# A change to a kernel

A Trainium2 kernel in raw Bass. Each change is traced through the code before it is run; then its result is given, and at the end why.

## The inputs

From the reference program:

~~~python
kernel_name = 'mk_decoder_preln_d1_seqx_r2_f2cef7'
~~~

The reference program's inputs, by name, type and shape:

~~~text
x: float32 [8, 224, 512]
ctx_1024: float32 [8, 750, 512]
mask_1x1xSxS2_fk0: float32 [1, 1, 224, 750]
L0_attn_qkv_w: float32 [1536, 512]
L0_attn_proj_w: float32 [512, 512]
L0_attn_proj_b: float32 [512]
L0_attn_curvature: float32 [1, 4, 1, 1]
L0_xattn_Wq: float32 [512, 512]
L0_xattn_bq: float32 [512]
L0_xattn_Wk: float32 [512, 512]
L0_xattn_bk: float32 [512]
L0_xattn_Wv: float32 [512, 512]
L0_xattn_bv: float32 [512]
L0_xattn_Wo: float32 [512, 512]
L0_xattn_bo: float32 [512]
L0_ffn_w_q: float32 [512, 2048]
L0_ffn_bn_gamma: float32 [2048]
L0_ffn_bn_beta: float32 [2048]
L0_ffn_keys: float32 [8, 128, 2, 128]
L0_ffn_down_embed: float32 [16384, 512]
L0_ffn_up_embed: float32 [16384, 512]
~~~

## The kernel

This version passes the check below. Parts that the changes do not touch are left out, as marked.

~~~python
from contextlib import ExitStack
import concourse.bass as bass
from concourse import mybir
F32 = mybir.dt.float32
U32 = mybir.dt.uint32
ALU = mybir.AluOpType
ACT = mybir.ActivationFunctionType
AX_X = mybir.AxisListType.X
B, S, D = 8, 224, 512
SC = 750
H, HD = 16, 32
N_SDPA, N_HYP, N_COS = 6, 4, 6
# ... lines 13 to 64 left out
def build_attention(nc, a, x2_dram):
    with ExitStack() as ctx:
# ... lines 67 to 263 left out
        def _(pe):
# ... lines 265 to 318 left out
            def front(b, q, place):
                if b is None:
                    return
                for stage, part in FRONT_PE.get((q, place), ()):
# ... lines 323 to 351 left out
            def project(out, w, t, kc):
                mm = nc.tensor.matmul(out[0:TT, :], act_t[:, kc, t * TT:(t + 1) * TT], w[:, kc, :],
                                      start=(kc == 0), stop=(kc == KC - 1))
                if kc == KC - 1:
                    mm.then_inc(proj_done.sem, 1)
# ... lines 357 to 367 left out
            def cross_out(prev, t):
# ... lines 369 to 373 left out
                for kc in range(KC):
                    project(ps_y, w_o, t, kc)
# ... lines 376 to 449 left out
            def middle(b, prev):
# ... lines 451 to 486 left out
                for t in range(NT):
                    pe.wait_ge(act_ready.sem, act_ready.at(b, t + 1))
                    for kc in range(KC):
                        project(bank[t], w_proj, t, kc)
# ... lines 491 to 526 left out
            for q in range(NQ):
                for place in range(4):
                    for stage, part in FRONT_PE.get((q, place), ()):
# ... lines 530 to 550 left out
        def _(dve):
# ... lines 552 to 617 left out
            def front(b, q, place):
                if b is None:
                    return
                for stage, part in FRONT_DVE.get((q, place), ()):
# ... lines 622 to 1015 left out
NTF = TOK // P
QC = 4
QN = TOK // QC
# ... lines 1019 to 1022 left out
SPT = TOP // HU
NV = NTF * SPT
# ... lines 1025 to 1029 left out
def build_experts(nc, a, out, x2_dram, acc, xn_all, xn_t, ident):
    with ExitStack() as ctx:
# ... lines 1032 to 1042 left out
        stats = sb("stats", [P, QC, 6])
# ... lines 1044 to 1065 left out
        soft = sb("soft", [P, NTF, TOP])
        soft_sum = sb("soft_sum", [P, NTF])
        idx_next = sb("idx_next", [P, PICK], U32)
        gate_next = sb("gate_next", [P, PICK])
        idx = sb("idx", [P, PICK], U32)
        gate = sb("gate", [P, PICK])
        hidden = sb("hidden", [P, 2, HU])
        active = sb("active", [P, 2, HU])
        weight = sb("weight", [P, 2, HU])
        diag = sb("diag", [P, TOP, P])
        ps_q = [psum(f"ps_q{i}", [P, 512]) for i in range(QC)]
        ps_m = [psum(f"ps_m{i}", [P, 512]) for i in range(2)]
        ps_out = [psum(f"ps_out{i}", [P, 512]) for i in range(2)]
        x2_in = [sem(f"x2_in{g}") for g in range(NTF // 2)]
        ident_made = sem("ident_made")
        row_var_ready = sem("row_var_ready")
        row_rstd_made = sem("row_rstd_made")
        row_bias_made = sem("row_bias_made")
        row_rstd_ready = sem("row_rstd_ready")
        xn_even = sem("xn_even")
        xn_odd = sem("xn_odd")
        xn_turned = sem("xn_turned")
        xn_t_ready = sem("xn_t_ready")
        small_in = sem("small_in")
        iota_ready = sem("iota_ready")
        w_loaded = [sem(f"w_loaded{s}") for s in range(2)]
        q_done = sem("q_done")
        bn_var = sem("bn_var")
        bn_std = sem("bn_std")
        affine_ready = sem("affine_ready")
        q_ready = sem("q_ready")
        sims_made = sem("sims_made")
        searched = sem("searched")
        soft_in = sem("soft_in")
        soft_out = sem("soft_out")
        idx_ready = sem("idx_ready")
        idx_here = sem("idx_here")
        rows_in = [sem(f"rows_in{g}") for g in range(RING)]
        rows_used = sem("rows_used")
        hidden_ready = sem("hidden_ready")
        active_ready = sem("active_ready")
        weight_ready = sem("weight_ready")
        diag_ready = sem("diag_ready")
        acc_done = sem("acc_done")
        out_stored = sem("out_stored")
        passed_dve = sem("passed_dve")
        passed_pool = sem("passed_pool")
        def nth(head, half):
            return 2 * head + half
        def uses(slot):
            return (NV - 1 - slot) // RING + 1
        def q_bank(head, half, c):
            if head == 0 and half == 1:
                return (ps_out[0], ps_out[1], ps_q[0], ps_q[1])[c]
            return ps_q[c]
        def piece_of(n0, n1):
            n = n1 - n0
            pair = q_t[:, 0:n * TOP * TOP].rearrange("p (t x y) -> p t x y", x=TOP, y=TOP)
            match = q_t[:, 0:2 * n * TOP * TOP].rearrange("p (s t k j) -> p s t k j", s=2, k=TOP, j=TOP)
            return pair, match
        def chunk_tiles(c):
            return -(-QN * (c + 1) // P)
        def group(g):
            return range(g * TPB, min(NTF, (g + 1) * TPB))
        PE_STEPS = {k: [] for k in range(40)}
        DVE_STEPS = {k: [] for k in range(40)}
        for half, (p0, m0) in enumerate(((0, 12), (12, 23))):
            for i in range(2 * QC):
                PE_STEPS[p0 + i].append(("project", half, i))
            for c in range(QC):
                DVE_STEPS[p0 + 2 * c + 3].append(("count", half, c))
            DVE_STEPS[p0 + 10].append(("affine", half, 0))
            for g in range(NG):
                PE_STEPS[m0 + g].append(("match", half, g))
                DVE_STEPS[m0 + g + 2].append(("search", half, g))
        for k, part in ((32, 0), (33, 1), (34, 2), (35, 3)):
            DVE_STEPS[k].append(("pairs", 0, part))
        for k, part in ((36, 0), (36, 1), (37, 2), (38, 3), (39, 4)):
            DVE_STEPS[k].append(("choice", 0, part))
        ACT_STEPS = {9: [("root", 0, 0)], 10: [("affine", 0, 0)], 21: [("root", 1, 0)], 22: [("affine", 1, 0)],
# ... lines 1146 to 1158 stand in the diff
            if h + 2 < HF and v >= NV - LEAD:
                found.append((h + 2, v - NV + LEAD))
            return found
        def two_before(h, t):
            return (h, t - 2) if t >= 2 else (h - 1, NTF - 2 + t)
        def run_heads(steps, unit, finish):
            for h in range(HF):
                for v in range(NV):
                    def step():
                        for head, k in steps_in(h, v):
                            steps(head, k)
                    unit(h, v // SPT, v % SPT, step)
            finish()
        block = ctx.enter_context(nc.Block())
        @block.sync
        def _(sp):
            x2_v = x2_dram.rearrange("(n p) d -> p n d", p=P)
            def x2_group(g):
                n = slice(2 * g, 2 * g + 2)
                sp.dma_start(acc[:, n, :], x2_v[:, n, :]).then_inc(x2_in[g], 16)
            w_v = a["ffn_wq"].rearrange("(c p) (f n) -> f p c n", p=P, n=KD)
            k_v = a["keys_t"].rearrange("p (f n) -> f p n", n=NK)
            def block_in(head, half):
                f = head + half * HF
                src = w_v[bass.ds(f, 1)].rearrange("o p c n -> (o p) c n")
                sp.dma_start(w_q[:, half], src).then_inc(w_loaded[half], 16)
                src = k_v[bass.ds(f, 1)].rearrange("o p n -> (o p) n")
                sp.dma_start(keys[:, half], src).then_inc(w_loaded[half], 16)
            for g in range(3):
                x2_group(g)
            block_in(0, 0)
            for g in range(3, NTF // 2):
                x2_group(g)
            sp.dma_start(gamma[:], a["gamma"]).then_inc(small_in, 16)
            sp.dma_start(beta[:], a["beta"]).then_inc(small_in, 16)
            block_in(0, 1)
            for h in range(HF - 1):
                for half in range(2):
                    sp.wait_ge(sims_made, NG * nth(h, half) + NG)
                    block_in(h + 1, half)
            for t in range(NTF):
                sp.wait_ge(acc_done, NTF * (HF - 1) + t + 1 + 2)
                sp.dma_start(out.rearrange("b s d -> (b s) d")[t * P:(t + 1) * P, :], acc[:, t, :])\
                    .then_inc(out_stored, 16)
            sp.wait_ge(out_stored, 16 * NTF)
        @block.gpsimd
        def _(pool):
            nc.gpsimd.memset(ident[:], 0.0)
            nc.gpsimd.memset(minus_half[:], -0.5).then_inc(ident_made, 1)
            pool.wait_ge(ident_made, 1)
            nc.gpsimd.affine_select(out=ident[:], in_=ident[:], compare_op=ALU.not_equal, fill=1.0, base=0,
                                    pattern=[[-1, P]], channel_multiplier=1).then_inc(ident_made, 1)
            nc.gpsimd.iota(eight[:], [[1, TOP]], channel_multiplier=0, allow_small_or_imprecise_dtypes=True)\
                .then_inc(iota_ready, 1)
            for g in range(NTF // 2):
                n = slice(2 * g, 2 * g + 2)
                pool.wait_ge(row_var_ready, g + 1)
                nc.gpsimd.tensor_tensor(row_rstd[:, n], row_var[:, n], minus_half[:], ALU.pow)\
                    .then_inc(row_rstd_made, 1)
                pool.wait_ge(row_rstd_made, g + 1)
                nc.gpsimd.tensor_tensor(row_bias[:, n], row_mean[:, n, 0], row_rstd[:, n], ALU.mult)\
                    .then_inc(row_bias_made, 1)
                pool.wait_ge(row_bias_made, g + 1)
                nc.gpsimd.tensor_scalar(row_bias[:, n], row_bias[:, n], -1.0, None, ALU.mult)\
                    .then_inc(row_rstd_ready, 1)
            table = a["experts"]
            for h in range(HF):
                for v in range(NV):
                    if h == 0 and v in (0, SPT * FIRST_TILES):
                        pool.wait_ge(idx_ready, 1 if v == 0 else 2)
                        pool.sem_inc(passed_pool, 1)
                    if h >= 1 and v == 0:
                        pool.wait_ge(idx_ready, h + 2)
                        pool.sem_inc(passed_pool, 1)
                    if h >= 1 and v % (NV // 2) == 0:
                        part = slice(v // (NV // 2) * PICK // 2, (v // (NV // 2) + 1) * PICK // 2)
                        nc.gpsimd.tensor_copy(idx[:, part], idx_next[:, part]).then_inc(idx_here, 1)
                        pool.wait_ge(idx_here, 2 * (h - 1) + v // (NV // 2) + 1)
                    last = v - RING if v >= RING else v + (NV - 1 - v) // RING * RING - NV
                    pool.wait_ge(rows_used, NV * h + last + 1 + RING)
                    pool.sem_inc(passed_pool, 1)
                    for k in range(HU):
                        e = v * HU + k
                        pool.indirect_dma_start(rows[:, v % RING, k, :], None, table[:, :],
                                                bass.IndirectOffsetOnAxis(ap=idx[:, e:e + 1], axis=0))\
                            .then_inc(rows_in[v % RING], 16)
        @block.tensor
        def _(pe):
            def project(head, half, i):
                n, c, part = nth(head, half), i // 2, i % 2
                if i == 0:
                    pe.wait_ge(w_loaded[half], 32 * head + 32)
                if part == 0:
                    if n == 0:
                        pe.wait_ge(xn_t_ready, chunk_tiles(c))
                    elif n == 1 and c < 2:
                        pe.wait_ge(xn_t_ready, NTF)
                    elif n == 1:
                        pe.wait_ge(q_ready, c - 1)
                    elif n == 2:
                        pe.wait_ge(q_ready, 2 * QC)
                    else:
                        pe.wait_ge(q_ready, QC * (n - 1) + c + 1)
                for kc in (2 * part, 2 * part + 1):
                    mm = nc.tensor.matmul(q_bank(head, half, c)[:, 0:QN], w_q[:, half, kc, :], xn_t[:, kc, c * QN:(c + 1) * QN],
                                          start=(kc == 0), stop=(kc == KC - 1))
                if part == 1:
                    mm.then_inc(q_done, 1)
            def match_keys(head, half, g):
                n = nth(head, half)
                pe.wait_ge(q_ready, QC * n + -(-P * TPB * (g + 1) // QN))
                if n >= 1 or g >= 2:
                    pe.wait_ge(searched, NG * n + g - 1)
                for i in group(g):
                    mm = nc.tensor.matmul(ps_m[g % 2][:, (i % TPB) * NK:(i % TPB + 1) * NK],
                                          q_t[:, i * P:(i + 1) * P], keys[:, half, :], start=True, stop=True)
# ... lines 1275 to 1280 stand in the diff
                step()
                if s == 0:
                    pe.wait_ge(acc_done, NTF * h + t + 1)
                for k in range(HU):
                    pe.wait_ge(diag_ready, HU * (NV * h + v) + k + 1)
                    mm = nc.tensor.matmul(ps_out[t % 2][:], diag[:, HU * (v % ND) + k, :], rows[:, v % RING, k, D:],
                                          start=(s == 0 and k == 0), stop=(s == SPT - 1 and k == HU - 1))
                mm.then_inc(rows_used, 1)
            def turn(n):
                if n % 2 == 0:
                    pe.wait_ge(xn_even, n // 2 + 1)
                else:
                    pe.wait_ge(xn_odd, n // 2 + 1)
                if n >= 2:
                    pe.wait_ge(xn_t_ready, n - 1)
                for c in range(KC):
                    mm = nc.tensor.transpose(ps_out[n % 2][:, c * P:(c + 1) * P], xn_all[:, n, c * P:(c + 1) * P],
                                             ident[:])
                mm.then_inc(xn_turned, 1)
            def first_head():
                pe.wait_ge(ident_made, 2)
                done = 0
                for c in range(QC):
                    for n in range(done, chunk_tiles(c)):
                        turn(n)
                    done = chunk_tiles(c)
                    for part in range(2):
                        project(0, 0, 2 * c + part)
                group_at = {1: (0, 1), 2: (2, 3), 3: (4, 5, 6)}
                for c in range(QC):
                    for part in range(2):
# ... lines 1312 to 1319 stand in the diff
        @block.vector
        def _(dve):
            def count(head, half, c):
                dve.wait_ge(q_done, QC * nth(head, half) + c + 1)
                nc.vector.bn_stats(stats[:, c, :], q_bank(head, half, c)[:, 0:QN])
                if c == QC - 1:
                    nc.vector.drain()
                    nc.vector.bn_aggr(mean_var[:], stats[:].rearrange("p c n -> p (c n)"))
                    nc.vector.drain()
                    nc.vector.tensor_scalar(var_eps[:], mean_var[:, 1:2], BN_EPS, None, ALU.add).then_inc(bn_var, 1)
            def affine(head, half):
                f = head + half * HF
                dve.wait_ge(bn_std, nth(head, half) + 1)
                nc.vector.reciprocal(rstd[:], std[:])
                nc.vector.drain()
                nc.vector.tensor_tensor(scale[:], rstd[:], gamma[:, bass.ds(f, 1)], ALU.mult)
                nc.vector.drain()
                nc.vector.tensor_tensor(shift[:], mean_var[:, 0:1], scale[:], ALU.mult)
                nc.vector.drain()
                nc.vector.tensor_tensor(shift[:], beta[:, bass.ds(f, 1)], shift[:], ALU.subtract)\
                    .then_inc(affine_ready, 1)
            def search(head, half, g):
                dve.wait_ge(sims_made, NG * nth(head, half) + g + 1)
                dve.sem_inc(passed_dve, 1)
                def sims(i):
                    return ps_m[g % 2][:, (i % TPB) * NK:(i % TPB + 1) * NK]
                for i in group(g):
                    nc.vector.max(best[:, half, i, :], sims(i))
                nc.vector.drain()
                for i in group(g):
                    last = nc.vector.max_index(best_at[:, half, i, :], best[:, half, i, :], sims(i))
                last.then_inc(searched, 1)
            def pairs(head, part, n0=0, n1=NTF):
                nc.vector.drain()
                pair = piece_of(n0, n1)[0]
                flat = pair.rearrange("p t x y -> p t (x y)")
                n = slice(n0, n1)
                if part == 0:
                    nc.vector.tensor_tensor(pair, spread(best[:, 0, n], 3, TOP), spread(best[:, 1, n], 2, TOP), ALU.add)
                    nc.vector.tensor_copy(best_at_f[:, :, n], best_at[:, :, n])
                elif part == 1:
                    for t in range(n0, n1):
                        nc.vector.max(top[:, t, :], flat[:, t - n0])
                else:
                    if part == 2:
                        nc.vector.tensor_tensor(soft[:, n], top[:, n], spread(top[:, n, 0], 2, TOP), ALU.subtract)\
                            .then_inc(soft_in, 1)
                    for t in range(n0, n1)[(part - 2) * (n1 - n0) // 2:(part - 1) * (n1 - n0) // 2]:
                        nc.vector.max_index(at[:, t, :], top[:, t, :], flat[:, t - n0])
            def choice(head, part, n0=0, n1=NTF):
                nc.vector.drain()
                match = piece_of(n0, n1)[1]
                picks = slice(n0 * TOP, n1 * TOP)
                if part == 0:
                    flat = at[:, n0:n1].rearrange("p t k -> p (t k)")
                    nc.vector.tensor_scalar(at_xy[:, 0, picks], flat, 3, None, ALU.logical_shift_right)
                    nc.vector.tensor_scalar(at_xy[:, 1, picks], flat, TOP - 1, None, ALU.bitwise_and)
                    nc.vector.drain()
                    nc.vector.tensor_copy(at_f[:, :, picks], at_xy[:, :, picks])
                elif part == 1:
                    for s in range(2):
                        nc.vector.tensor_tensor(match[:, s].rearrange("p t k j -> p (t k) j"),
                                                spread(at_f[:, s, picks], 2, TOP),
                                                spread(eight[:], 1, (n1 - n0) * TOP), ALU.is_equal)
                elif part == 2:
                    for s in range(2):
                        nc.vector.tensor_tensor(match[:, s], match[:, s], spread(best_at_f[:, s, n0:n1], 2, TOP),
                                                ALU.mult)
                elif part == 3:
                    for s in range(2):
                        nc.vector.tensor_reduce(chosen[:, s, picks], match[:, s].rearrange("p t k j -> p (t k) j"),
                                                AX_X, ALU.add)
                else:
                    picked, gates = (idx, gate) if head == 0 else (idx_next, gate_next)
                    nc.vector.scalar_tensor_tensor(picked[:, picks], chosen[:, 0, picks], float(NK),
                                                   chosen[:, 1, picks], ALU.mult, ALU.add).then_inc(idx_ready, 1)
                    dve.wait_ge(soft_out, 1 + n0 // FIRST_TILES if head == 0 else head + 2)
                    nc.vector.tensor_reduce(soft_sum[:, n0:n1], soft[:, n0:n1], AX_X, ALU.add)
                    nc.vector.drain()
                    nc.vector.reciprocal(soft_sum[:, n0:n1], soft_sum[:, n0:n1])
# ... lines 1400 to 1402 left out
            def steps(head, k):
                for stage, half, part in DVE_STEPS.get(k, ()):
# ... lines 1405 to 1414 left out
            def add_rows(h, t):
                if h < 0:
                    return
                dve.wait_ge(rows_used, NV * h + SPT * (t + 1) + RING)
                nc.vector.tensor_tensor(acc[:, t, :], acc[:, t, :], ps_out[t % 2][:], ALU.add).then_inc(acc_done, 1)
            def unit(h, t, s, step):
# ... lines 1421 to 1435 left out
                dve.wait_ge(active_ready, NV * h + v + 1)
# ... lines 1437 to 1456 left out
            def first_head():
# ... lines 1458 to 1469 left out
                for g in range(NG):
                    search(0, 0, g)
                    if 1 <= g <= QC:
# ... lines 1473 to 1489 left out
        def _(act):
# ... lines 1491 to 1493 left out
            def affine(head, half):
# ... lines 1495 to 1498 left out
                for c in range(QC):
# ... lines 1500 to 1504 left out
            def steps(head, k):
                for stage, half, part in ACT_STEPS.get(k, ()):
# ... lines 1507 to 1512 left out
            def unit(h, t, s, step):
                v = SPT * t + s
                b = v % 2
                act.wait_ge(hidden_ready, NV * h + v + 1)
                nc.scalar.activation(active[:, b, :], hidden[:, b, :], ACT.Gelu_apprx_tanh).then_inc(active_ready, 1)
                act.wait_ge(weight_ready, NV * h + v + 1)
                act.wait_ge(rows_used, NV * h + v - ND + 1 + RING)
# ... lines 1520 to 1591 left out
~~~

## The check

Each version is built for the chip and then run in the instruction-level simulator with its race detector on. The run must end, and the outputs must be finite and agree with the reference within bounds. A version can fail by a data race, a semaphore race, a deadlock, NaN or inf, wrong values, a read of memory that it has not written, or a refusal by the build. The simulator fills memory that was never written with NaN and refuses most reads of bytes that still belong to an earlier tile.

## Change 1, to the kernel above

~~~diff
--- before.py
+++ after.py
@@ -1146,13 +1146,16 @@
                      35: [("soften", 0, 0)]}
         N_STEPS = 40
         LEAD = 20
-        FIRST_TURNS = [0, 3, 6, 8, 10, 13, 16, 18, 20]
+        AHEAD = 2 * QC
+        FIRST_TURNS = [0, *(min(N_STEPS, AHEAD + 2 + 3 * v // 2) for v in range(NV))]
+        SECOND_TURNS = [0, 1, 2, 3, 4, 5, 6, 7, 8, 10, 12, 13, 14, 15, 16, 17, 18, 20]
+        SECOND_AT = NV - len(SECOND_TURNS) + 1
         def steps_in(h, v):
             if h == 0:
-                if 2 * v < N_STEPS:
-                    return [(1, 2 * v), (1, 2 * v + 1)]
-                turn = v - N_STEPS // 2
-                return [(2, k) for k in range(FIRST_TURNS[turn], FIRST_TURNS[turn + 1])]
+                found = [(1, k) for k in range(FIRST_TURNS[v], FIRST_TURNS[v + 1])]
+                if v >= SECOND_AT:
+                    found += [(2, k) for k in range(SECOND_TURNS[v - SECOND_AT], SECOND_TURNS[v - SECOND_AT + 1])]
+                return found
             found = []
             if h + 1 < HF and v + LEAD < N_STEPS:
                 found.append((h + 1, v + LEAD))
@@ -1275,6 +1278,8 @@
                 mm.then_inc(sims_made, 1)
             def steps(head, k):
                 for stage, half, part in PE_STEPS.get(k, ()):
+                    if head == 1 and k < AHEAD:
+                        continue
                     (project if stage == "project" else match_keys)(head, half, part)
             def unit(h, t, s, step):
                 v = SPT * t + s
@@ -1312,8 +1317,11 @@
                         project(0, 1, 2 * c + part)
                     for g in group_at.get(c, ()):
                         match_keys(0, 0, g)
+                ahead_at = {2: (0, 1, 2, 3, 4), 4: (5,), 5: (6,), 6: (7,)}
                 for g in range(NG):
                     match_keys(0, 1, g)
+                    for i in ahead_at.get(g, ()):
+                        project(1, 0, i)
             pe.sem_inc(rows_used, RING)
             first_head()
             run_heads(steps, unit, lambda: None)
~~~

### Trace

1. The diff, hunk by hunk.
   - Hunk 1: `FIRST_TURNS` becomes a per-unit table for head 1. `SECOND_TURNS` and `SECOND_AT` place head 2 in the late units of head 0, and `steps_in` may return both. This moves when `ps_q`, `ps_m`, `q_t`, `stats` and `best` are used.
   - Hunk 2: TensorE skips steps of head 1 with `k < AHEAD`.
   - Hunk 3: `project(1, 0, i)` is issued between calls of `match_keys(0, 1, g)`. It touches `w_q[:, 0]`, `xn_t`, `ps_q[0..3]`, `w_loaded[0]`, `q_ready` and `q_done`.

2. Sizes. TOK = 8·224 = 1792, so NTF = 14 and QN = 448. The old table has 9 entries for `v - 20`, so NV = 28, SPT = 2 and HU = 4. `group_at` names groups 0 to 6, so NG = 7 with two tiles each.

3. Table for head 1. `AHEAD` = 8, so entry v+1 is min(40, 10 + 3v//2): 0, 10, 11, 13, 14, 16, 17, 19, 20, 22, 23, 25, … 35, 37, 38, 40, 40. Unit 0 takes steps 0–9, unit 1 takes 10, unit 2 takes 11–12, unit 18 takes 35–36, unit 19 takes 37 and unit 20 takes 38–39. Later units are empty. There are 29 entries, so index v+1 = 28 exists, and each step occurs once.

4. Table for head 2. It has 18 entries, so `SECOND_AT` = 11. Unit 11 takes step 0, unit 19 takes 8–9, unit 20 takes 10–11, and unit 27 takes index 16, which is 18–19. The last index is 17, in bounds. At h = 1, v = 0 the old rule gives (2, 20), so no step is lost or repeated.

5. Does the skip drop anything but the projections moved? `PE_STEPS[p0 + i]` with p0 = 0 puts `project` half 0 at steps 0–7, and matches begin at 12. `ahead_at` holds 0–4, 5, 6, 7: eight calls, in order. Each matches one skipped call.

6. Can `project(1, 0, 0)` wait for ever? It waits for `w_loaded[0]` at 64. SP issues `block_in(1, 0)` after `sims_made` reaches 7. Those seven increments come from `match_keys(0, 0, g)`, all issued before the `(0, 1)` loop. For n = 2 it then waits `q_ready` at 8, meaning all four chunks of n = 1. Those need the counts and affine of half 1, fed by `project(0, 1, …)`, also issued earlier. Neither wait needs a later match of half 1. The `q_t` waits inside ScalarE's affine are left out, but the half-0 matches they could concern precede this point.

7. Is a bank overwritten under a reader? n = 1 used `ps_out[0]`, `ps_out[1]`, `ps_q[0]`, `ps_q[1]`; the new calls write `ps_q[0..3]`. VectorE's count of n = 1 precedes its drains and `affine_ready`. ScalarE's chunk reads end in `q_ready`. The wait `pe.wait_ge(q_ready, 2 * QC)` therefore covers both readers, and banks 2 and 3 have older readers.

8. i = 4 opens the group in `ps_q[2]` and i = 5 closes it after matches g = 3 and 4. Those use `start=True`, which by the Trainium skill's PSUM page clears written-bits over the whole bank. Their bank is `ps_m[g % 2]`, another tensor, so the partial sum in `ps_q[2]` survives.

9. Weights: `w_q[:, 0]` is next overwritten by `block_in(2, 0)`, after `sims_made` reaches 21. TensorE reaches that count only after the eight projections, and the skill states that matmuls complete in program order. This closes the overwrite.

10. Unit 0 on VectorE now runs counts at steps 3, 5, 7, 9, needing `q_done` up to 12. All were issued in TensorE's first head. ScalarE's root (step 9) is in unit 0 and VectorE's affine (step 10) in unit 1, so `bn_std` = 3 comes from an earlier unit. For half 1, 21 is in unit 8 and 22 in unit 9. For head 2, 9 is in unit 19 and 10 in unit 20.

11. Do matches and searches still interleave? From g = 2 on, a match at step k waits for the search at VectorE's step k, and that search waits for the match at k − 2; g = 0 and g = 1 wait for the last two searches of the half before. No later unit holds more than two steps of one head, so k − 2 lies in an earlier unit. In unit 2, match (1, 0, 0) waits `q_ready` 9, from ScalarE's step 10 in unit 1. With `diag` holding TOP = 8 blocks and HU = 4 to a unit, ND is 2, so ScalarE's unit 1 wants only RING + 0 of `rows_used`, supplied at the start. No cycle appears.

12. `q_t` doubles as scratch for `pairs` and `choice`. Does head 2's affine overwrite head 1's scratch? Unit 20 lists head 1 first: step 38 does the last reduce of `match`, 39 follows, then head 2's step 10 runs and raises `affine_ready` behind drains. ScalarE writes `q_t` as the consumer of that stage. Earlier, head 1's matches of half 1 end at step 29 (unit 14) and its searches at 31 (unit 15), before `pairs` at 32 (unit 16).

13. Head 2's projections start in unit 11 and wait `q_ready` at 13 + c. n = 3's affine is step 22 in unit 9, so the banks are free by count. Head 1's remaining matches use `ps_m`. Counts of head 2 write `stats` from its step 3, after head 1's last count at 21. Searches of head 2 start at step 14 (after unit 21), when `best` of head 1 has been consumed.

14. Softmax: `soft_in` at step 34 is unit 17, soften at 35 is unit 18, and `choice` part 4 at 39 is unit 20. `idx_next` is read by GpSimd only at h = 1 behind `idx_ready` 3, so one unit later than before does no harm.

15. One place stays partly unseen: head 0's second piece of `choice`, whose index GpSimd awaits at v = SPT·FIRST_TILES, also uses `q_t`. Head 1's affine moved from unit 5 to unit 1. If that piece ran within units 1 to 5, the scratch would be overwritten. The deciding lines of VectorE's `first_head` and `unit` are left out. The printed lines show only `first_head` preparing head 0, and no step table entry for head 0.

16. Forecast: the riskiest new access is the early write of `ps_q[0]` by `project(1, 0, 0)`, closed by `pe.wait_ge(q_ready, 2 * QC)`. The tables cover every step once and the waits have earlier suppliers. Passing is expected, with the residue of step 15.

Verdict before the run: it passes the check (chance of passing: 77 in 100).

### Result

The version passed the check. It also gave the right result on a Trainium2 chip.

## Why change 1 passed

A near version deadlocked:

~~~text
DeadlockException: Deadlock detected!
simulate(): machine quiescent with 22 timeline(s) still parked — deadlock:
  Core 0: ACT waits for DVE, DVE waits for ACT.
  Core 0: ACT is stuck at I-24367 (EventSemaphore, just before kernel.py:1529): e_weight_ready (Sem212) is 1 and must be >= 2. DVE I-21148 (TensorTensor, kernel.py:1445) would add 1, but comes 7 instructions after I-21140, where DVE is stuck; 222 more instructions would add to it.
  Core 0: DVE is stuck at I-21140 (Reciprocal, kernel.py:1341): e_bn_std (Sem194) is 2 and must be >= 3. ACT I-24373 (Activation, kernel.py:1501) would add 1, but comes 6 instructions after I-24367, where ACT is stuck; 13 more instructions would add to it.
[cut]
~~~

From that version to this one:

~~~diff
--- before.py
+++ after.py
@@ -1148,6 +1148,6 @@
         LEAD = 20
         AHEAD = 2 * QC
-        FIRST_TURNS = [0, *(min(N_STEPS, AHEAD + 3 * v // 2) for v in range(1, NV + 1))]
-        SECOND_TURNS = [0, 1, 2, 3, 4, 5, 6, 7, 8, 10, 12, 13, 14, 15, 16, 17, 18, 19, 20]
+        FIRST_TURNS = [0, *(min(N_STEPS, AHEAD + 2 + 3 * v // 2) for v in range(NV))]
+        SECOND_TURNS = [0, 1, 2, 3, 4, 5, 6, 7, 8, 10, 12, 13, 14, 15, 16, 17, 18, 20]
         SECOND_AT = NV - len(SECOND_TURNS) + 1
         def steps_in(h, v):
~~~

The tight place is step 9 against step 10 of head 1: `ACT_STEPS` has `9: [("root", 0, 0)]`, and VectorE's affine waits for `bn_std` at step 10. The message shows the order inside a unit. ACT is parked on `weight_ready` >= 2, which is `NV * h + v + 1` for unit 1 of head 0, and the increment of `bn_std` comes 6 instructions later. DVE is parked at the Reciprocal, 7 instructions before its increment of `weight_ready`. So root and affine in one unit wait on each other.

The near table reads 0, 9, 11, …: unit 1 held steps 9 and 10. Its entries 21, 23 put 21 and 22 together in unit 9 as well. The passing line `AHEAD + 2 + 3 * v // 2` gives 0, 10, 11, …, 20, 22, 23: root 9 in unit 0, affine 10 in unit 1; root 21 in unit 8, affine 22 in unit 9. `SECOND_TURNS` puts head 2's step 9 in unit 19 and step 10 in unit 20.

The rule comes from the code's tables and waits plus the message: ScalarE's root must fall in an earlier unit than VectorE's affine.

The trace in hindsight. The forecast was right. Step 10 decided it: "`bn_std` = 3 comes from an earlier unit", with 9 in unit 0 and 10 in unit 1, 21 in unit 8 and 22 in unit 9, and 9 and 10 of head 2 in units 19 and 20. It did not say that sharing a unit would deadlock; ScalarE's printed `unit` reaches its `weight_ready` wait with no `step()` before it, but VectorE's order of `step()` and its `weight_ready` increment is in left-out lines and shown by the message. Steps 6 and 12 rested in part on left-out lines of ScalarE's affine, and step 15 stayed open on VectorE's `first_head` and `unit`. The pass settles that doubt for the simulator; the chip run gave the right result too.

To carry over. When a table that deals pipeline steps to loop units is rewritten, list each unit's steps and check that a producer step and its waiting consumer do not share a unit, if the producer's engine first waits there for work that the consumer's engine issues behind that waiting consumer.
